# A change to a kernel

A Trainium2 kernel in raw Bass. Each change is traced through the code before it is run; then its result is given, and at the end why.

## The inputs

From the reference program:

~~~python
kernel_name = 'mk_decoder_preln_d1_seqx_r2_f2e85b'
~~~

The reference program's inputs, by name, type and shape:

~~~text
x: float32 [2, 2048, 512]
ctx_1024: float32 [2, 154, 512]
mask_BxS2_bf0: bool [2, 154]
L0_attn_w_qkv: float32 [1536, 512]
L0_attn_w_out: float32 [512, 512]
L0_xattn_Wq: float32 [512, 512]
L0_xattn_bq: float32 [512]
L0_xattn_Wk: float32 [512, 512]
L0_xattn_bk: float32 [512]
L0_xattn_Wv: float32 [512, 512]
L0_xattn_bv: float32 [512]
L0_xattn_Wo: float32 [512, 512]
L0_xattn_bo: float32 [512]
L0_ffn_index_b: int32 [1024]
L0_ffn_index_t: int32 [1024]
L0_ffn_sw1: float32 [256, 512]
L0_ffn_sb1: float32 [256]
L0_ffn_sw2: float32 [256, 512]
L0_ffn_sb2: float32 [256]
L0_ffn_sw3: float32 [512, 256]
L0_ffn_sb3: float32 [512]
L0_ffn_s_ln_g: float32 [256]
L0_ffn_s_ln_b: float32 [256]
L0_ffn_sg_w: float32 [1, 512]
L0_ffn_sg_b: float32 [1]
L0_ffn_eg_w: float32 [8, 512]
L0_ffn_eg_b: float32 [8]
L0_ffn_exp_bias: float32 [8]
L0_ffn_ew1: float32 [8, 256, 512]
L0_ffn_eb1: float32 [8, 256]
L0_ffn_ew2: float32 [8, 256, 512]
L0_ffn_eb2: float32 [8, 256]
L0_ffn_ew3: float32 [8, 512, 256]
L0_ffn_eb3: float32 [8, 512]
L0_ffn_sel_ln_g: float32 [256]
L0_ffn_sel_ln_b: float32 [256]
~~~

## The kernel

This version passes the check below. Parts that the changes do not touch are left out, as marked.

~~~python
from contextlib import ExitStack
import concourse.bass as bass
from concourse import mybir
ALU = mybir.AluOpType
ACT = mybir.ActivationFunctionType
AX = mybir.AxisListType
F32 = mybir.dt.float32
F32R = mybir.dt.float32r
BF16 = mybir.dt.bfloat16
I32 = mybir.dt.int32
P = 128
B, S, D = 2, 2048, 512
H, HD = 16, 32
DC = D // P
BLK = 512
TPB = BLK // P
NBLK = B * S // BLK
# ... lines 18 to 25 left out
E = 8
# ... lines 27 to 29 left out
    def sem(name):
        taken.append(nc.alloc_semaphore(prefix + name))
        return taken[-1]
# ... lines 33 to 39 left out
def project_qkv(nc, x_rows, wqk_t, wv_t, eye, q_hi, q_lo, k_hi, k_lo, v_rows, ctx_t, wk_t, xv_t, bk_cols, bv,
                pad, pad_cols, causal_q, causal_k, xk_parts, xv_rows, bias_rows, bias_scaled, mask_q, mask_k):
    with ExitStack() as ctx:
        sb = lambda name, shape, dt=F32: ctx.enter_context(nc.sbuf_tensor(name, shape, dt))
        sem = stage_semaphores(nc, ctx, "a_")
# ... lines 45 to 90 left out
        w_loaded = [sem(f"w_loaded{n}") for n in range(3)]
# ... lines 92 to 94 left out
        consts = sem("consts")
# ... lines 96 to 100 left out
        x_blocks = x_rows.rearrange("(n t p) d -> n p t d", t=TPB, p=P)
        v_blocks = v_rows.rearrange("(n t p) d -> n p t d", t=TPB, p=P)
# ... lines 103 to 109 stand in the diff
            body(NBLK // 2 - 1, 1, True)
        def first(i, u):
            return isinstance(i, int) and i == 0 and u == 0
# ... lines 113 to 115 left out
        with nc.Block() as block:
            @block.sync
            def _(sp):
# ... lines 119 to 130 left out
                for n, source in enumerate((wqk_t[:, 0:D], wqk_t[:, D:2 * D], wv_t)):
                    sp.dma_start(WEIGHTS[n][0], weight_rows(source)).then_inc(w_loaded[n], 16)
# ... lines 133 to 142 left out
                sp.dma_start(bias_rows.unsqueeze(0), bias_row[0:1]).then_inc(ctx_stored, 16)
# ... lines 144 to 164 left out
                for name in stored:
                    sp.wait_ge(stored[name], 16 * NBLK)
                sp.wait_ge(ctx_stored, 16 * (3 * (P // HD) + 5))
            @block.gpsimd
            def _(pool):
                pool.memset(minus_half[:], -0.5).then_inc(consts, 1)
                pool.wait_ge(consts, 1)
# ... lines 172 to 177 left out
                    pool.tensor_copy(kt_h[:, b], kt[:, b]).then_inc(k_high, 1)
                for b in range(B):
# ... lines 180 to 186 stand in the diff
                def norm(i, u):
                    dve.wait_ge(x_loaded[u], i * 16 + 16)
                    for t in range(TPB):
                        dve.bn_stats(stats[:, t], x_in[:, u, t]).then_inc(stats_done, 1)
                    dve.wait_ge(stats_done, count(i, u, TPB, TPB))
                    dve.sem_inc(stats_seen, 1)
                    for t in range(TPB):
                        dve.bn_aggr(moments[:, t], stats[:, t]).then_inc(moments_done, 1)
                    dve.wait_ge(moments_done, count(i, u, TPB, TPB))
                    dve.tensor_scalar(var_eps[:], moments[:, :, 1], EPS, None, ALU.add).then_inc(eps_added, 1)
                    dve.wait_ge(rstd_done, count(i, u, 1, 1))
                    if not first(i, u):
                        dve.wait_ge(xt_in_psum, count(i, u, TPB, 0))
                    for t in range(TPB):
                        dve.tensor_scalar(x_norm[:, t], x_in[:, u, t], moments[:, t, 0:1], rstd[:, t:t + 1],
                                          ALU.subtract, ALU.mult).then_inc(normed, 1)
                def transposed(i, u):
                    for t in range(TPB):
                        dve.wait_ge(xt_high, count(i, u, TPB, t + 1))
                        dve.tensor_tensor(xt_l[:, u, :, t * P:(t + 1) * P], ps_t[:, t % 2],
                                          xt_h[:, u, :, t * P:(t + 1) * P].bitcast(F32),
                                          ALU.subtract).then_inc(xt_low, 1)
                def group(i, u, g):
# ... lines 210 to 212 left out
                    dve.tensor_tensor(qk_l_out[:, g], ps_g[:, g % 4], qk_h_out[:, g].bitcast(F32),
                                      ALU.subtract).then_inc(group_low, 1)
# ... lines 215 to 244 left out
                for n, (raw, high, low) in enumerate(WEIGHTS):
                    dve.wait_ge(w_high, n + 1)
                    dve.tensor_tensor(low, raw, high.bitcast(F32), ALU.subtract).then_inc(w_low, 1)
# ... lines 248 to 251 left out
            def _(act):
                def transposed(i, u):
                    for t in range(TPB):
                        act.wait_ge(xt_in_psum, count(i, u, TPB, t + 1))
                        act.activation(xt_h[:, u, :, t * P:(t + 1) * P], ps_t[:, t % 2], ACT.Copy).then_inc(xt_high, 1)
# ... lines 257 to 277 left out
                for c in range(DC):
                    act.wait_ge(ctx_k_done, c + 1)
                    act.activation(kt[:, :, c], ps_x[:, c % 2, 0:B * SC].rearrange("p (b k) -> p b k", b=B), ACT.Identity,
                                   bias=bk_sb[:, c:c + 1]).then_inc(k_biased, 1)
# ... lines 282 to 348 left out
def self_attention(nc, q_hi, q_lo, k_hi, k_lo, v_rows, eye, attn_t, k_stack, v_sb, wo_t, wq_t, next_w, next_raw, next_h, next_l, next_a,
                   dens_rows, recip_rows):
    HEADS = 4
# ... lines 352 to 380 left out
    with ExitStack() as ctx:
        sb = lambda name, shape, dt=F32: ctx.enter_context(nc.sbuf_tensor(name, shape, dt))
        sem = stage_semaphores(nc, ctx, "b_")
# ... lines 384 to 401 left out
        ps_d = ctx.enter_context(nc.psum_tensor("ps_d", [P, BLK], F32))
# ... lines 403 to 456 left out
        with nc.Block() as block:
            @block.sync
            def _(sp):
# ... lines 460 to 497 left out
                def load_ahead(i, w, last):
                    c, n = w // BPB, w % BPB
                    if last and c == 1:
                        if n == 0:
                            sp.wait_ge(next_w_copied, 32)
                            for n in range(2):
                                sp.dma_start(next_raw[:, n], weight_rows(next_w[n])).then_inc(next_w_loaded, 16)
                            sp.wait_ge(pv_done, at(i, BPB - 1, KT, KT))
                            sp.dma_start(next_a, attn_t.rearrange("b (c p) (n k) -> b n p c k", p=P, k=BLK)[0, 0])\
                              .then_inc(next_a_loaded, 16)
                    elif c == 1 or i > 0:
                        behind = (i, BPB - 1) if c else (i - 1, UPB - 1)
                        if n < 2:
                            load_k(2 * i + 1 + c, 1 - c, range(2 * n, 2 * n + 2))
                        elif n == 2:
                            sp.wait_ge(pv_done, at(*behind, KT, KT))
                            load_v(2 * i + 1 + c, 1 - c)
                def body(i, last):
# ... lines 516 to 524 stand in the diff
                load_q(0, 0, 0)
                load_k(0, 0)
# ... lines 527 to 773 left out
            def _(act):
# ... lines 775 to 806 left out
                def body(i, last):
                    for w in range(UPB):
                        one = after(i, w)
                        for k in range(KT):
# ... lines 811 to 820 left out
                            if last and w == UPB - 2 and k in (4, 11):
                                n = (4, 11).index(k)
                                act.wait_ge(next_w_loaded, 32)
                                act.activation(next_h[:, n], next_raw[:, n], ACT.Copy).then_inc(next_high, 1)
# ... lines 825 to 832 left out
def attention_to_queries(nc, x_rows, attn_t, w_h, w_l, first_a, bq_cols, eye, x1_rows, q_parts,
                         q_out):
    with ExitStack() as ctx:
        sb = lambda name, shape, dt=F32: ctx.enter_context(nc.sbuf_tensor(name, shape, dt))
        sem = stage_semaphores(nc, ctx, "c_")
# ... lines 838 to 855 left out
        small_loaded, consts = sem("small_loaded"), sem("consts")
# ... lines 857 to 871 left out
        def first(i, u):
            return isinstance(i, int) and i == 0 and u == 0
        def final_pair(i):
            return isinstance(i, int) and i == NBLK // 2 - 1
        def count(i, u, per, c):
            return i * (2 * per) + (u * per + c)
# ... lines 878 to 884 stand in the diff
            body(NBLK // 2 - 1, 1, True)
        def store_part(engine, i, u, s, heads, stored):
            for j in heads:
                engine.dma_start(q_blocks[2 * i + u][s, j], q_out[j * HD:(j + 1) * HD, u, s].bitcast(F32)).then_inc(stored, 16)
        stats_seen = sem("stats_seen")
        with nc.Block() as block:
            @block.sync
            def _(sp):
                def load_x(n, slot):
                    sp.dma_start(x_in[:, slot], x_blocks[n]).then_inc(x_loaded[slot], 16)
                def load_a(n, slot):
                    sp.dma_start(a_raw[:, slot], a_blocks[n // BPB, n % BPB]).then_inc(a_loaded[slot], 16)
# ... lines 897 to 906 stand in the diff
                store_x1(0, 0)
                load(2, 0)
                def body(i, u, last):
                    if not last:
                        i2, u2 = (i, 1) if u == 0 else (i + 1, 0)
                        store_x1(i2, u2)
                        if not (final_pair(i) or (isinstance(i, int) and i == NBLK // 2 - 2 and u == 1)):
                            load(2 * i2 + (u2 + 2), u2)
                    sp.wait_ge(group_high, count(i, u, DC, DC))
                    store_part(sp, i, u, 0, range(4), q_stored[u])
                    if not last:
                        sp.wait_ge(group_low, count(i, u, DC, DC))
# ... lines 919 to 925 stand in the diff
                    body(i, 0, False)
                    body(i, 1, i == NBLK // 2 - 1)
                for s in range(2):
                    sp.wait_ge(x1_stored[s], 16 * NBLK // 2)
                sp.wait_ge(q_stored[0], 16 * Q_DMAS * NBLK // 2)
                sp.wait_ge(q_stored[1], 16 * Q_DMAS * NBLK // 2 - 32)
                sp.wait_ge(last_stored, 32)
            @block.gpsimd
# ... lines 934 to 940 stand in the diff
                store_part(pool, NBLK // 2 - 1, 1, 1, range(2, 4), last_stored)
            @block.vector
            def _(dve):
                def split(i, u):
                    dve.wait_ge(a_high, count(i, u, 1, 1))
                    if not (isinstance(i, int) and i == 0):
                        dve.wait_ge(proj_done, count(i, u, TPB, -TPB))
                    raw = first_a if first(i, u) else a_raw[:, u]
                    dve.tensor_tensor(a_l[:, u], raw, a_h[:, u].bitcast(F32), ALU.subtract).then_inc(a_low, 1)
                def residual(i, u):
                    dve.wait_ge(x_loaded[u], i * 16 + 16)
                    if not (isinstance(i, int) and i == 0):
                        dve.wait_ge(x1_stored[u], i * 16)
                    for t in range(TPB):
                        dve.wait_ge(proj_done, count(i, u, TPB, t + 1))
                        dve.tensor_tensor(x1[:, u, t], ps_p[:, t % 2], x_in[:, u, t], ALU.add).then_inc(resid_done, 1)
# ... lines 957 to 962 stand in the diff
                    dve.sem_inc(stats_seen, 1)
                    for t in range(TPB):
                        dve.bn_aggr(moments[:, t], stats[:, t]).then_inc(moments_done, 1)
                    dve.wait_ge(moments_done, count(i, u, TPB, TPB))
                    dve.tensor_scalar(var_eps[:], moments[:, :, 1], EPS, None, ALU.add).then_inc(eps_added, 1)
                def norm(i, u):
                    dve.wait_ge(rstd_done, count(i, u, 1, 1))
                    if not first(i, u):
                        dve.wait_ge(xt_in_psum, count(i, u, TPB, 0))
                    for t in range(TPB):
                        dve.tensor_scalar(x_norm[:, t], x1[:, u, t], moments[:, t, 0:1], rstd[:, t:t + 1],
                                          ALU.subtract, ALU.mult).then_inc(normed, 1)
                def transposed(i, u, tiles):
                    for t in tiles:
                        dve.wait_ge(xt_high, count(i, u, TPB, t + 1))
                        dve.tensor_tensor(xt_l[:, u, :, t * P:(t + 1) * P], ps_t[:, t % 2],
                                          xt_h[:, u, :, t * P:(t + 1) * P].bitcast(F32), ALU.subtract).then_inc(xt_low, 1)
# ... lines 980 to 986 left out
                def body(i, u, last):
                    i2, u2 = (i, 1) if u == 0 else (i + 1, 0)
                    if not last:
                        if not first(i, u):
                            residual(i2, u2)
                        norm(i2, u2)
                    for g in range(DC):
                        group(i, u, g)
                        if g == 1 and not (last or final_pair(i)):
                            split(i + 1, u)
                        if g >= 2 and not last:
# ... lines 998 to 1004 stand in the diff
                transposed(0, 0, range(TPB))
                blocks(dve, body)
            @block.scalar
            def _(act):
                def split(i, u):
                    if not first(i, u):
                        act.wait_ge(a_loaded[u], i * 16 + 16 * u)
                    if not (isinstance(i, int) and i == 0):
                        act.wait_ge(proj_done, count(i, u, TPB, -TPB))
                    act.activation(a_h[:, u], first_a if first(i, u) else a_raw[:, u], ACT.Copy).then_inc(a_high, 1)
                def transposed(i, u, tiles):
                    for t in tiles:
                        act.wait_ge(xt_in_psum, count(i, u, TPB, t + 1))
                        act.activation(xt_h[:, u, :, t * P:(t + 1) * P], ps_t[:, t % 2], ACT.Copy).then_inc(xt_high, 1)
                def body(i, u, last):
                    if not (last or final_pair(i)):
                        split(i + 1, u)
                    for g in range(DC):
                        act.wait_ge(group_done, count(i, u, DC, g + 1))
                        if g == 0 and not (isinstance(i, int) and i == 0):
                            act.wait_ge(q_stored[u], i * (16 * Q_DMAS))
                        act.activation(q_out[:, u, 0, g], ps_g[:, g], ACT.Identity, bias=bq_sb[:, g:g + 1]).then_inc(group_high, 1)
# ... lines 1027 to 1034 stand in the diff
                store_part(act, NBLK // 2 - 1, 1, 1, range(2), q_stored[1])
            @block.tensor
            def _(pe):
                PARTS = ((0, 0), (0, 1), (1, 0))
                a, w, xt = (a_h, a_l), (w_h, w_l), (xt_h, xt_l)
                def project(i, u):
                    pe.wait_ge(a_low, count(i, u, 1, 1))
                    for t in range(TPB):
                        if not (first(i, u) and t < 2):
# ... lines 1044 to 1080 left out
                pe.wait_ge(small_loaded, 32)
                transposes(0, 0, range(TPB))
                blocks(pe, body)
def cross_attention(nc, q_parts, xk_parts, xv_rows, pad_row, pad_scaled, mask_q, mask_k, eye, eye_bf, attn_t, weights_ahead,
                    x1_rows, next_x, next_h, next_l):
    HEADS = 4
    QUADS = H // HEADS
    UNITS = NBLK * QUADS
    with ExitStack() as ctx:
        sb = lambda name, shape, dt=F32: ctx.enter_context(nc.sbuf_tensor(name, shape, dt))
        sem = stage_semaphores(nc, ctx, "d_")
# ... lines 1092 to 1095 left out
        TILES = HEADS * 2
# ... lines 1097 to 1124 left out
        ps_d = ctx.enter_context(nc.psum_tensor("xps_d", [P, BLK], F32))
# ... lines 1126 to 1155 left out
        with nc.Block() as block:
# ... lines 1157 to 1382 left out
            def _(act):
# ... lines 1384 to 1389 left out
                def exponentials(u, t):
# ... lines 1391 to 1393 left out
                    bias = {} if causal(u) else {"bias": pad_bias[:, batch(u), t % 2:t % 2 + 1]}
# ... lines 1395 to 1409 left out
                for u in range(UNITS + 1):
# ... lines 1411 to 1417 left out
                    if u == UNITS - 1:
                        act.wait_ge(next_loaded, 128)
                        act.activation(next_h, ahead_raw[:].rearrange("p a c d -> p (a c) d"), ACT.Copy).then_inc(next_high, 1)
                    if exists(u - 1):
                        sums_out(u - 1)
def shared_feed_forward(nc, x1_rows, attn_t, first_x, a_h, a_l, w_h, w_l, w3_h, w3_l, bo, b12, b3, gamma, beta, eye,
                        h_rows, shared_rows, out_rows):
    with ExitStack() as ctx:
        sb = lambda name, shape, dt=F32: ctx.enter_context(nc.sbuf_tensor(name, shape, dt))
        sem = stage_semaphores(nc, ctx, "e_")
        bias_raw = sb("e_bias_raw", [1, 2 * D])
        bias_rows = sb("e_bias_rows", [P, 2 * D], F32R)
# ... lines 1430 to 1458 left out
        w_loaded, bias_high, bias_low, consts = (sem(n) for n in ("w_loaded", "bias_high", "bias_low", "consts"))
        loaded = [sem(f"block_loaded{s}") for s in range(2)]
        LOADS = 2
        bo_loaded, bo_added, a_high, a_low = (sem(n) for n in ("bo_loaded", "bo_added", "a_high", "a_low"))
# ... lines 1463 to 1477 left out
        def first(i, u):
            return isinstance(i, int) and i == 0 and u == 0
        def final_pair(i):
            return isinstance(i, int) and i == NBLK // 2 - 1
# ... lines 1482 to 1484 left out
            return i * (2 * per) + (u * per + c)
# ... lines 1486 to 1492 stand in the diff
            body(NBLK // 2 - 1, 1, True)
        stats_seen = sem("stats_seen")
        z_stats_seen = sem("z_stats_seen")
        with nc.Block() as block:
            @block.sync
            def _(sp):
                def load(n, u):
                    sp.dma_start(a_raw[:, u], a_blocks[n // BPB, n % BPB]).then_inc(loaded[u], 16)
                    sp.dma_start(x_in[:, u], x1_blocks[n]).then_inc(loaded[u], 16)
                sp.dma_start(bo_all[:], bo.partition_broadcast(P)).then_inc(bo_loaded, 16)
                for dst, src in ((ident[:], eye), (bias_raw[:, 0:D], b12.unsqueeze(0)), (bias_raw[:, D:2 * D], b3.unsqueeze(0)),
                                 (gamma_all[:], gamma.partition_broadcast(P)),
                                 (beta_all[:], beta.partition_broadcast(P))):
                    sp.dma_start(dst, src).then_inc(w_loaded, 16)
                load(1, 1)
                def advance(i, u, more):
                    if more:
                        sp.wait_ge(resid_done, count(i, u, TPB, TPB))
                        load(2 * i + (u + 2), u)
                    sp.wait_ge(normed, count(i, u, TPB, TPB))
                    sp.dma_start(h_blocks[2 * i + u], h_out[:, u]).then_inc(h_stored[u], 16)
                def body(i, u, last):
                    if not last:
                        i2, u2 = following(i, u)
                        advance(i2, u2, not (final_pair(i) or (isinstance(i, int) and i == NBLK // 2 - 2 and u == 1)))
# ... lines 1518 to 1520 left out
                    sp.dma_start(out_blocks[2 * i + u], out_sb[:]).then_inc(out_stored, 16)
# ... lines 1522 to 1528 stand in the diff
                    body(i, 0, False)
                    body(i, 1, i == NBLK // 2 - 1)
                for s in range(2):
                    sp.wait_ge(h_stored[s], 16 * NBLK // 2)
                sp.wait_ge(shared_stored, 16 * NBLK)
                sp.wait_ge(out_stored, 16 * NBLK)
            @block.gpsimd
            def _(pool):
                def add_bias(i, u):
                    if not first(i, u):
                        pool.wait_ge(loaded[u], i * (16 * LOADS) + 16 * LOADS * u)
                    rows = first_x if first(i, u) else x_in[:, u]
                    for t in range(TPB):
                        pool.tensor_tensor(rows[:, t], rows[:, t], bo_all[:], ALU.add).then_inc(bo_added, 1)
# ... lines 1543 to 1554 left out
                def body(i, u, last):
                    z_affine(i, u)
                    if not last:
                        rsqrt(*following(i, u), 0)
# ... lines 1559 to 1572 stand in the diff
                rsqrt(0, 0, 1)
                add_bias(0, 1)
                blocks(pool, body)
            @block.vector
            def _(dve):
                dve.sem_inc(a_low, 1)
                def split(i, u):
                    dve.wait_ge(a_high, count(i, u, 1, 1))
                    if not first(i, u):
                        dve.wait_ge(proj_done, count(i, u, TPB, 0))
                    dve.tensor_tensor(a_l[:], a_raw[:, u], a_h[:].bitcast(F32), ALU.subtract).then_inc(a_low, 1)
                def residual(i, u, tiles):
                    rows = first_x if first(i, u) else x_in[:, u]
                    for t in tiles:
                        dve.wait_ge(bo_added, count(i, u, TPB, t + 1))
                        dve.wait_ge(proj_done, count(i, u, TPB, t + 1))
                        dve.tensor_tensor(x2[:, u, t], ps_p[:, t % 2], rows[:, t], ALU.add).then_inc(resid_done, 1)
                def residual_stats(i, u, half):
                    for t in range(2 * half, 2 * half + 2):
                        dve.wait_ge(resid_done, count(i, u, TPB, t + 1))
                        dve.bn_stats(stats[:, t], x2[:, u, t]).then_inc(stats_done, 1)
                    dve.wait_ge(stats_done, count(i, u, TPB, 2 * half + 2))
                    dve.sem_inc(stats_seen, 1)
                    for t in range(2 * half, 2 * half + 2):
                        dve.bn_aggr(moments[:, t], stats[:, t]).then_inc(moments_done, 1)
                    dve.wait_ge(moments_done, count(i, u, TPB, 2 * half + 2))
                    dve.tensor_scalar(var_eps[:, 2 * half:2 * half + 2], moments[:, 2 * half:2 * half + 2, 1], EPS, None, ALU.add)\
                       .then_inc(eps_added, 1)
                def norm(i, u, half):
                    dve.wait_ge(rstd_done, count(i, u, 2, half + 1))
                    if not first(i, u):
                        dve.wait_ge(xt_in_psum, count(i, u, TPB, 0))
                    if not (isinstance(i, int) and i == 0):
                        dve.wait_ge(h_stored[u], i * 16)
                    for t in range(2 * half, 2 * half + 2):
                        dve.tensor_scalar(h_out[:, u, t], x2[:, u, t], moments[:, t, 0:1], rstd[:, t:t + 1],
                                          ALU.subtract, ALU.mult).then_inc(normed, 1)
                def transposed(i, u, tiles):
                    for t in tiles:
                        dve.wait_ge(xt_high, count(i, u, TPB, t + 1))
                        dve.tensor_tensor(xt_l[:, u, :, t * P:(t + 1) * P], ps_t[:, t % 2],
                                          xt_h[:, u, :, t * P:(t + 1) * P].bitcast(F32), ALU.subtract).then_inc(xt_low, 1)
                def gate(i, u, last):
# ... lines 1616 to 1632 left out
                    for t in range(TPB):
                        dve.tensor_scalar(gated[:, t], gated[:, t], z_moments[:, t, 0:1], z_rstd[:, t:t + 1],
                                          ALU.subtract, ALU.mult).then_inc(z_normed, 1)
# ... lines 1636 to 1644 left out
                def body(i, u, last):
# ... lines 1646 to 1661 left out
                    if not last:
                        norm(*following(i, u), 1)
# ... lines 1664 to 1668 left out
                    if not last:
                        if not final_pair(i):
# ... lines 1671 to 1688 stand in the diff
                def split(i, u):
                    act.wait_ge(loaded[u], i * (16 * LOADS) + 16 * LOADS * u)
                    if not first(i, u):
                        act.wait_ge(proj_done, count(i, u, TPB, 0))
                    act.activation(a_h[:], a_raw[:, u], ACT.Copy).then_inc(a_high, 1)
                def transposed(i, u, tiles):
                    for t in tiles:
                        act.wait_ge(xt_in_psum, count(i, u, TPB, t + 1))
                        act.activation(xt_h[:, u, :, t * P:(t + 1) * P], ps_t[:, t % 2], ACT.Copy).then_inc(xt_high, 1)
                def body(i, u, last):
# ... lines 1699 to 1701 left out
                    for t in range(TPB + 1):
                        if t < TPB:
                            act.wait_ge(zt_in_psum, count(i, u, TPB, t + 1))
                            act.activation(zt_h[:, t], ps_z[:, t % 2, 0:HF], ACT.Copy).then_inc(zt_high, 1)
                        if t == TPB - 1 and not last:
                            transposed(*following(i, u), range(2))
                        if t:
                            if t == 1 and not first(i, u):
                                act.wait_ge(shared_stored, count(i, u, 16, 0))
                            act.wait_ge(down_done, count(i, u, TPB, t))
                            act.activation(shared_out[:, t - 1], ps_f[:, (t - 1) % 2], ACT.Copy).then_inc(shared_done, 1)
                    if not last:
                        transposed(*following(i, u), range(2, TPB))
# ... lines 1715 to 1720 stand in the diff
            @block.tensor
            def _(pe):
                PARTS = ((0, 0), (0, 1), (1, 0))
                a, w, w3, xt, zt = (a_h, a_l), (w_h, w_l), (w3_h, w3_l), (xt_h, xt_l), (zt_h, zt_l)
                def project(i, u, tiles):
                    pe.wait_ge(a_low, count(i, u, 1, 1))
                    for t in tiles:
                        if not (first(i, u) and t < 2):
# ... lines 1729 to 1799 left out
                pe.wait_ge(w_loaded, 5 * 16)
                transposes(0, 0, range(TPB))
                pe.wait_ge(bias_low, 1)
                pe.wait_ge(consts, 5)
                blocks(pe, body)
def selected_experts(nc, h_rows, shared_rows, out_rows, index_b, index_t, gate_t, gate_bias, exp_bias,
                     w12_t, w3_t, bias, gamma, beta, eye, before, ramp, slot_table):
    MT = M // P
    TILES = MT + E - 1
# ... lines 1809 to 1812 left out
    with ExitStack() as ctx:
        sb = lambda name, shape, dt=F32: ctx.enter_context(nc.sbuf_tensor(name, shape, dt))
        sem = stage_semaphores(nc, ctx, "f_")
# ... lines 1816 to 1823 left out
        biased, at_max = sb("biased", [P, MT, E]), sb("at_max", [P, MT, E])
# ... lines 1825 to 1827 left out
        one_hot, picked = sb("one_hot", [P, MT, E]), sb("picked", [P, MT, E])
        top_score = sb("top_score", [P, MT])
        before_sb, ones_sb = sb("before_sb", [P, P]), sb("f_ones", [P, P])
        sums = [sb(f"f_sums{n}", [P, 4 + MT, E]) for n in range(4)]
        tile_sums = [sb(f"f_tile_sums{n}", [P, 4 + E]) for n in range(4)]
        place = sb("place", [P, MT, E])
# ... lines 1834 to 1840 stand in the diff
        shared_in = sb("shared_in", [P, 2, D])
# ... lines 1842 to 1848 stand in the diff
        z_stats, z_moments = sb("f_z_stats", [P, 2, 6]), sb("f_z_moments", [P, 2, 2])
# ... lines 1850 to 1852 left out
        ps_u = ctx.enter_context(nc.psum_tensor("f_ps_u", [P, 2, D], F32))
        ps_d = ctx.enter_context(nc.psum_tensor("f_ps_d", [P, 2, D], F32))
        ps_z = ctx.enter_context(nc.psum_tensor("f_ps_z", [P, 2, D], F32))
        idx_loaded, small_loaded, ident_loaded = sem("idx_loaded"), sem("small_loaded"), sem("ident_loaded")
        w12_loaded, w3_loaded = sem("w12_loaded"), sem("w3_loaded")
        consts, blanked, cleared = sem("consts"), sem("blanked"), sem("cleared")
# ... lines 1859 to 1862 left out
        counted, placed, mapped, scattered_slots, slots_loaded = (
            sem(n) for n in ("counted", "placed", "mapped", "scattered_slots", "slots_loaded"))
        tile_gathered = [sem(f"tile_gathered{b}") for b in range(RING)]
        shared_gathered = [sem(f"shared_gathered{b}") for b in range(2)]
        out_gathered = [sem(f"out_gathered{s}") for s in range(TILES)]
        xt_in_psum, xt_copied, up_done, silu_done, gated_done, stats_done, moments_done, eps_added = (
            sem(n) for n in ("xt_in_psum", "xt_copied", "up_done", "silu_done", "gated_done", "stats_done",
                             "moments_done", "eps_added"))
# ... lines 1871 to 1876 stand in the diff
            @block.sync
            def _(sp):
# ... lines 1879 to 1881 left out
                sp.dma_start(gate[:], gate_t.rearrange("(c p) n -> p c n", p=P)).then_inc(small_loaded, 16)
                sp.dma_start(gate_bias_all[:], gate_bias.partition_broadcast(P)).then_inc(small_loaded, 16)
                sp.dma_start(exp_bias_all[:], exp_bias.partition_broadcast(P)).then_inc(small_loaded, 16)
                sp.dma_start(ramps[:], ramp).then_inc(small_loaded, 16)
# ... lines 1886 to 1892 stand in the diff
                for e in range(E):
                    sp.dma_start(w12[:, e], w12_t[e].rearrange("(c p) n -> p c n", p=P)).then_inc(w12_loaded, 16)
                for e in range(E):
# ... lines 1896 to 1899 left out
            def _(pool):
                def rows_of(s):
                    return bass.IndirectOffsetOnAxis(slots[:, s, 0:1].bitcast(I32), axis=0)
# ... lines 1903 to 1922 left out
                                            bounds_check=B * S - 1, oob_is_err=False).then_inc(scattered, 16)
# ... lines 1924 to 1934 stand in the diff
                    pool.indirect_dma_start(slot_table, bass.IndirectOffsetOnAxis(slot_i[:, m:m + 1], axis=0),
# ... lines 1936 to 1946 left out
                pool.wait_ge(small_loaded, 16 * SMALL)
# ... lines 1948 to 1971 left out
                pool.wait_ge(scattered, 16 * TILES)
            @block.vector
            def _(dve):
# ... lines 1975 to 1991 left out
                dve.wait_ge(small_loaded, 16 * SMALL)
# ... lines 1993 to 2016 left out
                dve.tensor_tensor(top_score[:], scores[:, :, 0], top_score[:], ALU.subtract).then_inc(routed, 1)
# ... lines 2018 to 2020 left out
                dve.tensor_copy(sums[0][:, 4:], totals).then_inc(mapped, 1)
                for n, step in enumerate((1, 2, 4)):
                    dve.wait_ge(mapped, n + 1)
                    dve.tensor_tensor(sums[n + 1][:, 4:], sums[n][:, 4:], sums[n][:, 4 - step:4 + MT - step], ALU.add)\
                       .then_inc(mapped, 1)
                dve.wait_ge(mapped, 4)
                counts = sums[3][:, 3 + MT]
                dve.tensor_tensor(over[:], counts.unsqueeze(2).to_broadcast([P, E, 8]),
                                  token_ramp.unsqueeze(1).to_broadcast([P, E, 8]), ALU.is_gt).then_inc(mapped, 1)
                dve.wait_ge(mapped, 5)
                dve.tensor_reduce(tile_sums[0][:, 4:], over[:], AX.X, ALU.add).then_inc(mapped, 1)
                for n, step in enumerate((1, 2, 4)):
                    dve.wait_ge(mapped, n + 6)
                    dve.tensor_tensor(tile_sums[n + 1][:, 4:], tile_sums[n][:, 4:], tile_sums[n][:, 4 - step:4 + E - step],
                                      ALU.add).then_inc(mapped, 1)
                within = ps_u[:, 0, 0:MT * E].rearrange("p (m e) -> p m e", e=E)
                dve.tensor_tensor(place[:], within, sums[3][:, 3:3 + MT], ALU.add).then_inc(mapped, 1)
                dve.wait_ge(mapped, 10)
                dve.scalar_tensor_tensor(out=place[:], in0=over_tiles(tile_sums[3][:, 3:3 + E]), scalar=float(P),
                                         in1=place[:], op0=ALU.mult, op1=ALU.add).then_inc(mapped, 1)
                dve.wait_ge(mapped, 11)
                dve.tensor_tensor(place[:], place[:], one_hot[:], ALU.mult).then_inc(mapped, 1)
                dve.wait_ge(mapped, 12)
                dve.tensor_reduce(slot_f[:], place[:], AX.X, ALU.add).then_inc(mapped, 1)
                dve.wait_ge(mapped, 13)
# ... lines 2046 to 2052 left out
                dve.tensor_tensor(past[:], tiles_ramp[:, 0:TILES].unsqueeze(2).to_broadcast([P, TILES, E]),
                                  tile_sums[3][:, 4:].unsqueeze(1).to_broadcast([P, TILES, E]), ALU.is_ge).then_inc(mapped, 1)
                dve.wait_ge(mapped, 14)
                dve.tensor_reduce(expert_f[:], past[:], AX.X, ALU.add).then_inc(mapped, 1)
                dve.wait_ge(mapped, 15)
                dve.tensor_scalar(expert_f[:], expert_f[:], float(E - 1), None, ALU.min).then_inc(mapped, 1)
                dve.wait_ge(mapped, 16)
# ... lines 2060 to 2066 stand in the diff
                        one = z_stats[:, s % 2]
                        dve.wait_ge(silu_done, s + 1)
                        dve.tensor_tensor(gated[:, s % RING], ps_u[:, s % 2, HF:D], gated[:, s % RING], ALU.mult)\
# ... lines 2070 to 2083 left out
                        dve.tensor_scalar(gated[:, s % RING], gated[:, s % RING], z_moments[:, s % 2, 0:1],
                                          z_rstd[:, s % 2:s % 2 + 1], ALU.subtract, ALU.mult).then_inc(normed, 1)
                    if s:
                        k = s - 1
                        dve.wait_ge(down_done, k + 1)
                        dve.wait_ge(lessened, k + 1)
                        dve.scalar_tensor_tensor(out=acc[:, k], in0=ps_d[:, k % 2], scalar=slots[:, k, 1:2],
# ... lines 2091 to 2096 stand in the diff
                        act.wait_ge(logits_in_psum, m - 1)
                    act.activation(ht[:, m % 2], ps_t[:, m % 2], ACT.Copy).then_inc(ht_copied, 1)
# ... lines 2099 to 2102 left out
                def tile_in(s):
                    if s < TILES:
# ... lines 2105 to 2107 left out
                        act.activation(xt[:, s % 2], ps_t[:, s % 2], ACT.Copy).then_inc(xt_copied, 1)
                tile_in(0)
                tile_in(1)
                for s in STEPS:
                    if s < TILES:
# ... lines 2113 to 2115 left out
                        act.activation(gated[:, s % RING], ps_u[:, s % 2, 0:HF], ACT.Silu).then_inc(silu_done, 1)
# ... lines 2117 to 2125 left out
            def _(pe):
# ... lines 2127 to 2134 left out
                pe.wait_ge(small_loaded, 16 * SMALL)
                for m in range(MT):
# ... lines 2137 to 2140 left out
                        mm = pe.transpose(ps_t[:, m % 2, c], h_sel[:, m, c * P:(c + 1) * P], ident[:])
                    mm.then_inc(ht_in_psum, 1)
# ... lines 2143 to 2149 stand in the diff
                pe.matmul(ps_u[:, 1, 0:MT * E], ones_sb[:], choices, start=True, stop=True).then_inc(counted, 1)
                pe.wait_ge(mapped, 19)
                def tile_in(s):
                    if s < TILES:
# ... lines 2154 to 2160 left out
                        mm.then_inc(xt_in_psum, 1)
                def up(s, expert):
# ... lines 2163 to 2169 stand in the diff
                    mm.then_inc(up_done, 1)
                def down(s, expert):
# ... lines 2172 to 2178 stand in the diff
                    mm.then_inc(down_done, 1)
# ... lines 2180 to 2185 stand in the diff
                        experts.append(pe.value_load(expert_i[0:1, s:s + 1], min_val=0, max_val=E - 1))
# ... lines 2187 to 2196 left out
                    if s == 1:
                        pe.wait_ge(w3_loaded, 16 * E)
                    if s:
                        down(s - 1, experts[s - 1])
def decoder_layer(nc, x_rows, wqk_t, wv_t, wo_t, ctx_t, xwq_t, xwk_t, xwv_t, xwo_t, xbq_cols, xbk_cols, xbv, xbo,
# ... lines 2202 to 2234 left out
    with ExitStack() as ctx:
        parts = lambda name, shape: (ctx.enter_context(nc.sbuf_tensor(name + "_h", shape, F32R)),
                                     ctx.enter_context(nc.sbuf_tensor(name + "_l", shape, F32R)))
# ... lines 2238 to 2248 left out
def kernel(**inputs):
# ... lines 2250 to 2257 left out
    arrays = dict(
# ... lines 2259 to 2268 left out
        shared_b12=np.concatenate([a["L0_ffn_sb1"], a["L0_ffn_sb2"]]),
# ... lines 2270 to 2272 left out
        gate_t=np.concatenate([a["L0_ffn_sg_w"], a["L0_ffn_eg_w"]]).T,
        gate_bias=np.concatenate([a["L0_ffn_sg_b"], a["L0_ffn_eg_b"]]), exp_bias=a["L0_ffn_exp_bias"],
        expert_w12_t=np.concatenate([a["L0_ffn_ew1"], a["L0_ffn_ew2"]], axis=1).transpose(0, 2, 1),
        expert_w3_t=a["L0_ffn_ew3"].transpose(0, 2, 1),
        expert_bias=np.concatenate([a["L0_ffn_eb1"], a["L0_ffn_eb2"], a["L0_ffn_eb3"]], axis=1),
        expert_gamma=a["L0_ffn_sel_ln_g"], expert_beta=a["L0_ffn_sel_ln_b"],
        eye=np.eye(P, dtype=np.float32),
# ... lines 2280 to 2286 stand in the diff
    args = [nc.dram_tensor("in_" + name, value.shape, mybir.dt.from_np(value.dtype), kind="ExternalInput").ap()
# ... lines 2288 to 2292 left out
~~~

## The check

Each version is built for the chip and then run in the instruction-level simulator with its race detector on. The run must end, and the outputs must be finite and agree with the reference within bounds. A version can fail by a data race, a semaphore race, a deadlock, NaN or inf, wrong values, a read of memory that it has not written, or a refusal by the build. The simulator fills memory that was never written with NaN and refuses most reads of bytes that still belong to an earlier tile. The race detector takes semaphore waits and drains, with what follows from them, as order. Queue order serves between TensorE's matmuls and transposes, except in the row-tile case below; on another engine it does not order a compute instruction's write after an earlier compute instruction's read, whatever the distance. It also counts as data races, when nothing orders them, two engines on one PSUM bank and 32-partition quadrant, reads included; two matmuls from different row tiles of one tiling mode into one bank and quadrant; and two Pool instructions in which different Q7 cores both read or both write the same 16 partitions, the cores being counted from each operand's start partition. A wait on an engine's compute instruction covers its earlier compute instructions. Most reads of SBUF or PSUM bytes last written under another tensor's name are refused, padding included.

## Change 1, to the kernel above

~~~diff
--- before.py
+++ after.py
@@ -103,7 +103,7 @@
         def blocks(engine, body):
             body(0, 0, False)
             body(0, 1, False)
-            with engine.Fori(1, NBLK // 2 - 1) as i:
+            for i in range(1, NBLK // 2 - 1):
                 body(i, 0, False)
                 body(i, 1, False)
             body(NBLK // 2 - 1, 0, False)
@@ -180,7 +180,7 @@
                     pool.wait_ge(k_high, b + 1)
                     pool.tensor_tensor(kt_l[:, b], kt[:, b], kt_h[:, b].bitcast(F32), ALU.subtract).then_inc(k_low, 1)
                 rsqrt(1)
-                with pool.Fori(2, NBLK) as n:
+                for n in range(2, NBLK):
                     rsqrt(n)
             @block.vector
             def _(dve):
@@ -516,9 +516,9 @@
                     for w in range(UPB):
                         if not begins(i, w):
                             reciprocals(*unit_before(i, w))
-                        load_ahead(i, w, last)
                         if not begins(i, w):
                             store(*unit_before(i, w))
+                        load_ahead(i, w, last)
                         if not last or w < BPB:
                             sp.wait_ge(item_done, items(i, w, item(i, w, KT - 1, HEADS - 1) + 1))
                             load_q(i * UPB + (w + 4), w % 4, w % BPB)
@@ -878,7 +878,7 @@
         def blocks(engine, body):
             body(0, 0, False)
             body(0, 1, False)
-            with engine.Fori(1, NBLK // 2 - 1) as i:
+            for i in range(1, NBLK // 2 - 1):
                 body(i, 0, False)
                 body(i, 1, False)
             body(NBLK // 2 - 1, 0, False)
@@ -897,10 +897,11 @@
                 def load(n, slot):
                     load_a(n, slot)
                     load_x(n, slot)
+                load_a(1, 1)
                 load_x(0, 0)
+                load_x(1, 1)
                 sp.dma_start(ident[:], eye).then_inc(small_loaded, 16)
                 sp.dma_start(bq_sb[:], bq_cols).then_inc(small_loaded, 16)
-                load(1, 1)
                 def store_x1(i, u):
                     sp.wait_ge(resid_done, count(i, u, TPB, TPB))
                     sp.dma_start(x1_blocks[2 * i + u], x1[:, u]).then_inc(x1_stored[u], 16)
@@ -919,7 +920,7 @@
                         store_part(sp, i, u, 1, range(4), q_stored[u])
                 body(0, 0, False)
                 body(0, 1, False)
-                with sp.Fori(1, NBLK // 2 - 2) as i:
+                for i in range(1, NBLK // 2 - 2):
                     body(i, 0, False)
                     body(i, 1, False)
                 for i in range(NBLK // 2 - 2, NBLK // 2):
@@ -934,7 +935,7 @@
             def _(pool):
                 pool.memset(minus_half[:], -0.5).then_inc(consts, 1)
                 pool.wait_ge(consts, 1)
-                with pool.Fori(0, NBLK) as n:
+                for n in range(0, NBLK):
                     pool.wait_ge(eps_added, n + 1)
                     pool.tensor_tensor(rstd[:], var_eps[:], minus_half[:], ALU.pow).then_inc(rstd_done, 1)
                 pool.wait_ge(group_low, NBLK * DC)
@@ -957,6 +958,8 @@
                         if t:
                             dve.wait_ge(resid_done, count(i, u, TPB, t))
                             dve.bn_stats(stats[:, t - 1], x1[:, u, t - 1]).then_inc(stats_done, 1)
+                        if first(i, u) and t == 1:
+                            split(0, 1)
                     dve.wait_ge(resid_done, count(i, u, TPB, TPB))
                     dve.bn_stats(stats[:, TPB - 1], x1[:, u, TPB - 1]).then_inc(stats_done, 1)
                     dve.wait_ge(stats_done, count(i, u, TPB, TPB))
@@ -998,7 +1001,6 @@
                             transposed(i2, u2, range(2 * g - 4, 2 * g - 2))
                 split(0, 0)
                 residual(0, 0)
-                split(0, 1)
                 dve.wait_ge(small_loaded, 32)
                 norm(0, 0)
                 residual(0, 1)
@@ -1027,8 +1029,8 @@
                         if g >= 2 and not last:
                             transposed(*((i, 1) if u == 0 else (i + 1, 0)), range(2 * g - 4, 2 * g - 2))
                 split(0, 0)
+                split(0, 1)
                 act.wait_ge(small_loaded, 32)
-                split(0, 1)
                 transposed(0, 0, range(TPB))
                 blocks(act, body)
                 act.wait_ge(group_low, NBLK * DC)
@@ -1486,7 +1488,7 @@
         def blocks(engine, body):
             body(0, 0, False)
             body(0, 1, False)
-            with engine.Fori(1, NBLK // 2 - 1) as i:
+            for i in range(1, NBLK // 2 - 1):
                 body(i, 0, False)
                 body(i, 1, False)
             body(NBLK // 2 - 1, 0, False)
@@ -1522,7 +1524,7 @@
                 advance(0, 0, True)
                 body(0, 0, False)
                 body(0, 1, False)
-                with sp.Fori(1, NBLK // 2 - 2) as i:
+                for i in range(1, NBLK // 2 - 2):
                     body(i, 0, False)
                     body(i, 1, False)
                 for i in range(NBLK // 2 - 2, NBLK // 2):
@@ -1559,14 +1561,14 @@
                         rsqrt(*following(i, u), 1)
                         if not final_pair(i):
                             add_bias(i + 1, u)
-                pool.wait_ge(bo_loaded, 16)
-                add_bias(0, 0)
                 pool.memset(bias_rows[:].bitcast(F32), 0.0).then_inc(consts, 1)
                 pool.memset(ones_rows[:].bitcast(F32), 0.0).then_inc(consts, 1)
                 pool.memset(minus_half[:], -0.5).then_inc(consts, 1)
                 pool.wait_ge(consts, 3)
                 for row in (0, 32):
                     pool.memset(ones_rows[row:row + 1].bitcast(F32), 1.0).then_inc(consts, 1)
+                pool.wait_ge(bo_loaded, 16)
+                add_bias(0, 0)
                 pool.wait_ge(consts, 5)
                 pool.wait_ge(w_loaded, 5 * 16)
                 rsqrt(0, 0, 0)
@@ -1671,18 +1673,16 @@
                             split(i + 1, u)
                 residual(0, 0, range(2))
                 residual_stats(0, 0, 0)
-                residual(0, 0, range(2, TPB))
-                residual_stats(0, 0, 1)
-                norm(0, 0, 0)
-                norm(0, 0, 1)
-                dve.wait_ge(w_loaded, 5 * 16)
-                dve.wait_ge(consts, 3)
-                dve.tensor_copy(bias_rows[0:1], bias_raw[:]).then_inc(bias_high, 1)
+                residual(0, 0, (2,))
                 dve.wait_ge(bias_high, 1)
                 dve.tensor_tensor(bias_rows[32:33], bias_raw[:], bias_rows[0:1].bitcast(F32), ALU.subtract)\
                    .then_inc(bias_low, 1)
+                residual(0, 0, (3,))
+                norm(0, 0, 0)
+                residual_stats(0, 0, 1)
+                norm(0, 0, 1)
+                transposed(0, 0, range(TPB))
                 split(0, 1)
-                transposed(0, 0, range(TPB))
                 blocks(dve, body)
             @block.scalar
             def _(act):
@@ -1715,6 +1715,9 @@
                         if not final_pair(i):
                             split(i + 1, u)
                 act.sem_inc(a_high, 1)
+                act.wait_ge(w_loaded, 5 * 16)
+                act.wait_ge(consts, 3)
+                act.activation(bias_rows[0:1], bias_raw[:], ACT.Copy).then_inc(bias_high, 1)
                 split(0, 1)
                 transposed(0, 0, range(TPB))
                 blocks(act, body)
@@ -1834,7 +1837,8 @@
         slot_f, slot_i = sb("slot_f", [P, MT]), sb("slot_i", [P, MT], I32)
         over, past = sb("over", [P, E, 8]), sb("past", [P, TILES, E])
         expert_f, expert_i = sb("expert_f", [P, TILES]), sb("expert_i", [P, TILES], I32)
-        chosen, chosen_all = sb("chosen", [P, TILES]), sb("chosen_all", [E, TILES, P])
+        BIAS_ROWS = 32 + E
+        chosen, chosen_all = sb("chosen", [P, TILES]), sb("chosen_all", [BIAS_ROWS, TILES, P], F32R)
         payload, blank, slots = sb("payload", [P, MT, 4]), sb("blank", [P, TILES, 4], I32), sb("slots", [P, TILES, 4])
         acc = sb("acc", [P, TILES, D])
         h_in = sb("h_in", [P, RING, D])
@@ -1842,7 +1846,7 @@
         xt = sb("f_xt", [P, 2, DC, P])
         w12 = sb("f_w12", [P, E, DC, D])
         w3 = sb("f_w3", [P, E, HC, D])
-        bias_sb = sb("f_bias", [E, 2 * D])
+        bias_raw, bias_rows = sb("f_bias", [E, 2 * D]), sb("f_bias_rows", [BIAS_ROWS, 2 * D], F32R)
         gamma_all, beta_all = sb("f_gamma_all", [P, HF]), sb("f_beta_all", [P, HF])
         ident = sb("f_identity", [P, P])
         gated = sb("f_gated", [P, RING, HF])
@@ -1871,6 +1875,7 @@
         rstd_done, normed, scaled, z_ready, zt_in_psum, zt_copied, down_done, lessened, acc_done, scattered = (
             sem(n) for n in ("rstd_done", "normed", "scaled", "z_ready", "zt_in_psum", "zt_copied", "down_done",
                              "lessened", "acc_done", "scattered"))
+        bias_high, bias_low = sem("bias_high"), sem("bias_low")
         stats_seen = sem("stats_seen")
         SMALL = 8
         with nc.Block() as block:
@@ -1886,7 +1891,7 @@
                 sp.dma_start(before_sb[:], before).then_inc(small_loaded, 16)
                 sp.dma_start(gamma_all[:], gamma.partition_broadcast(P)).then_inc(small_loaded, 16)
                 sp.dma_start(beta_all[:], beta.partition_broadcast(P)).then_inc(small_loaded, 16)
-                sp.dma_start(bias_sb[:], bias).then_inc(small_loaded, 16)
+                sp.dma_start(bias_raw[:], bias).then_inc(small_loaded, 16)
                 sp.wait_ge(consts, 1)
                 sp.dma_start(slot_table.rearrange("(p j) c -> p j c", p=P), blank[:].bitcast(F32)).then_inc(blanked, 16)
                 sp.wait_ge(h_gathered[MT - 1], 16)
@@ -1924,11 +1929,12 @@
                 pool.memset(blank[:], NO_ROW).then_inc(consts, 1)
                 pool.memset(minus_half[:], -0.5).then_inc(consts, 1)
                 pool.memset(ones_sb[:], 1.0).then_inc(consts, 1)
+                pool.memset(bias_rows[:].bitcast(F32), 0.0).then_inc(consts, 1)
                 pool.wait_ge(idx_done, 5)
                 for m in range(MT):
                     pool.indirect_dma_start(h_sel[:, m], None, h_rows,
                                             bass.IndirectOffsetOnAxis(row_idx[:, m:m + 1], axis=0)).then_inc(h_gathered[m], 16)
-                pool.wait_ge(consts, 3)
+                pool.wait_ge(consts, 4)
                 pool.wait_ge(blanked, 16)
                 pool.wait_ge(placed, 4)
                 for m in range(MT):
@@ -2060,7 +2066,11 @@
                 dve.tensor_copy(expert_i[:], expert_f[:]).then_inc(mapped, 1)
                 dve.tensor_scalar(chosen[:], expert_f[:], lane, None, ALU.is_equal).then_inc(mapped, 1)
                 dve.wait_ge(mapped, 18)
-                dve.tensor_copy(chosen_all[:], chosen[0:E].unsqueeze(2).to_broadcast([E, TILES, P])).then_inc(mapped, 1)
+                dve.tensor_copy(chosen_all[:], chosen[0:BIAS_ROWS].unsqueeze(2).to_broadcast([BIAS_ROWS, TILES, P]))\
+                   .then_inc(mapped, 1)
+                dve.wait_ge(bias_high, 1)
+                dve.tensor_tensor(bias_rows[32:32 + E], bias_raw[:], bias_rows[0:E].bitcast(F32), ALU.subtract)\
+                   .then_inc(bias_low, 1)
                 dve.wait_ge(slots_loaded, 16)
                 for s in STEPS:
                     if s < TILES:
@@ -2091,6 +2101,9 @@
                                                  in1=acc[:, k], op0=ALU.mult, op1=ALU.add).then_inc(acc_done, 1)
             @block.scalar
             def _(act):
+                act.wait_ge(small_loaded, 16 * SMALL)
+                act.wait_ge(consts, 4)
+                act.activation(bias_rows[0:E], bias_raw[:], ACT.Copy).then_inc(bias_high, 1)
                 for m in range(MT):
                     act.wait_ge(ht_in_psum, m + 1)
                     if m >= 2:
@@ -2143,7 +2156,7 @@
                     if m:
                         logits_of(m - 1)
                 logits_of(MT - 1)
-                pe.wait_ge(consts, 3)
+                pe.wait_ge(consts, 4)
                 pe.wait_ge(routed, 6)
                 choices = one_hot[:].rearrange("p m e -> p (m e)")
                 pe.matmul(ps_u[:, 0, 0:MT * E], before_sb[:], choices, start=True, stop=True)
@@ -2163,7 +2176,7 @@
                     pe.wait_ge(xt_copied, s + 1)
                     if s >= 2:
                         pe.wait_ge(gated_done, s - 1)
-                    pe.matmul(ps_u[:, s % 2], chosen_all[:, s], bias_sb[:, 0:D], start=True, stop=False)
+                    pe.matmul(ps_u[:, s % 2], chosen_all[:, s], bias_rows[:, 0:D], start=True, stop=False)
                     for c in range(DC):
                         mm = pe.matmul(ps_u[:, s % 2], xt[:, s % 2, c], w12[:, bass.ds(expert, 1), c],
                                        start=False, stop=(c == DC - 1))
@@ -2172,7 +2185,7 @@
                     pe.wait_ge(zt_copied, s + 1)
                     if s >= 2:
                         pe.wait_ge(acc_done, s - 1)
-                    pe.matmul(ps_d[:, s % 2], chosen_all[:, s], bias_sb[:, D:2 * D], start=True, stop=False)
+                    pe.matmul(ps_d[:, s % 2], chosen_all[:, s], bias_rows[:, D:2 * D], start=True, stop=False)
                     for c in range(HC):
                         mm = pe.matmul(ps_d[:, s % 2], zt[:, s % 2, c], w3[:, bass.ds(expert, 1), c],
                                        start=False, stop=(c == HC - 1))
@@ -2180,6 +2193,7 @@
                 tile_in(0)
                 tile_in(1)
                 pe.wait_ge(w12_loaded, 16 * E)
+                pe.wait_ge(bias_low, 1)
                 experts = []
                 for s in STEPS:
                     if s < TILES:
@@ -2280,7 +2294,7 @@
         eye_bits=np.eye(P, dtype=np.uint16) * np.uint16(0x3F80),
         before=np.triu(np.ones((P, P), np.float32), 1),
         ramp=np.concatenate([np.tile(np.concatenate([np.arange(16), P * np.arange(8), E - np.arange(E)]), (P, 1)),
-                             np.arange(P)[:, None]], axis=1).astype(np.float32),
+                             np.arange(P)[:, None] % 32], axis=1).astype(np.float32),
     )
     arrays = {name: np.ascontiguousarray(value) for name, value in arrays.items()}
     nc = bacc.Bacc("TRN2", target_bir_lowering=False, num_devices=1)
~~~

### Trace

1. The hunks, in order.
- `project_qkv`: `engine.Fori` and `pool.Fori` become Python loops.
- `self_attention` SP: `load_ahead` moves behind `store`.
- `attention_to_queries`: loops unrolled; `load_a(1, 1)` and `load_x(1, 1)` go ahead of the `small_loaded` DMAs; DVE `split(0, 1)` moves into `residual(0, 0)` at t = 1; ACT `split(0, 1)` moves ahead of the `small_loaded` wait. Touches `a_h`, `a_l`, `a_high`, `a_low`.
- `shared_feed_forward`: loops unrolled; Pool `add_bias(0, 0)` moves behind the memsets; DVE prologue reordered; the copy into `bias_rows[0:1]` moves from DVE to ACT. Touches `stats`, `moments`, `var_eps`, `bias_high`.
- `selected_experts`: `chosen_all` becomes `[40, TILES, P]` F32R; `bias_raw` and `bias_rows [40, 1024]` replace `bias_sb`; new `bias_high`, `bias_low`; a fourth `consts` memset; waits on `consts` 3 become 4; bias matmuls read `bias_rows`.
- `kernel`: lane column becomes `arange(P) % 32`.

2. Unrolling makes `i` an int in the middle trips. NBLK = 8, so `blocks` runs i = 1, 2 in the loop. `first` needs i = 0, `final_pair` needs i = 3, so both stay false. On SP, `range(1, 2)` gives i = 1 only, and `i == NBLK // 2 - 2` needs 2. The `i == 0` tests stay false. Counts are unchanged, for example `count(2, 1, 4, 4)` = 16 + 8 = 24.

3. `load_ahead` behind `store`: do its DMAs lose a wait? They now follow every wait they followed before plus those of `store`. Does `store` lose one? It no longer follows `sp.wait_ge(pv_done, ...)` or `next_w_copied` of the same unit. `store` handles the unit before; its body is left out. `next_a` reads `attn_t[0, 0]`, and more stores are now issued before it. A deadlock would need `store` to wait on work that needs this unit's `load_ahead`; its `load_k` and `load_v` serve chunk `2 * i + 1 + c`, a later one, and ACT waits for `next_w_loaded` only at `w == UPB - 2`.

4. `attention_to_queries` loads. `a_loaded[1]`, `x_loaded[0]`, `x_loaded[1]` each get one increment of 16, as before. ACT `split(0, 1)` waits `a_loaded[1] >= 16` and uses no bias or identity, so passing `small_loaded` costs nothing; `bq_sb` is read later, behind `act.wait_ge(small_loaded, 32)`.

5. DVE `split(0, 1)` inside `residual(0, 0)`: it waits `a_high >= count(0, 1, 1, 1)` = 2, met by ACT's second copy, which depends only on the DMA. It writes `a_l[:, 1]` for the first time and raises `a_low` to 2, the value `project(0, 1)` waits for. It touches neither `x1` nor `stats`; the `resid_done` waits around it remain. `residual(0, 1)` has `first` false, so the split is emitted once.

6. Pool in `shared_feed_forward`. `consts` still counts 1, 2, 3, a wait, then 4, 5. `add_bias(0, 0)` keeps `pool.wait_ge(bo_loaded, 16)`. It works on `first_x` and `bo_all`, which the `ones_rows` memsets just ahead do not touch.

7. The moved copy. ACT waits `w_loaded >= 80` (all five DMAs, `bias_raw` among them) and `consts >= 3` (zeroing of `bias_rows`) before writing row 0. DVE loses both waits. Is its subtract still ordered? `dve.wait_ge(bias_high, 1)` follows ACT's copy, which follows both waits, so the read of `bias_raw` and the write of row 32 are covered. Both inputs start at partition 0. No other DVE instruction uses `w_loaded` data.

8. The DVE prologue. New order: `residual(0,0,0..1)`, `residual_stats(0,0,0)`, tile 2, subtract, tile 3, `norm(0,0,0)`, `residual_stats(0,0,1)`, `norm(0,0,1)`.
- `resid_done` rises 1 to 4 in tile order; `residual_stats(…,1)` waits 3 and 4.
- `norm(0,0,0)` waits `rstd_done >= 1`. Pool's `rsqrt(0, 0, 0)` sits behind `w_loaded`, and half 0 of `var_eps` is already produced (`eps_added` 1). The body of `rsqrt` is left out. `norm(0,0,0)` reads `moments[:, 0:2]`, covered by `moments_done >= 2`; half 1 then writes `stats` and `moments` 2 and 3, disjoint slices.
- `normed` rises 1 to 4 in tile order, and PE's `transposes(0, 0)` waits for it tile by tile.

9. `transposed(0, 0)` ahead of `split(0, 1)` on DVE: a cycle? DVE needs `xt_high`, from ACT after its `split(0, 1)`, which needs `loaded[1] >= 32` and `proj_done >= 4`. PE reaches 4 once `ps_p` slots are freed by tiles 0 and 1. PE then runs `transposes(0, 0)` before `blocks`, by the printed tail, and `a_low >= 2` belongs to `project(0, 1)`. The PE lines between are left out; the printed tail shows no use of `a_low` 2 before the transposes. DVE's split still waits `a_high >= 2` and `proj_done >= 4` before writing `a_l`.

10. `selected_experts`, writers of `bias_rows`. Pool zeroes all 40 rows, raising `consts` to 4. ACT waits `small_loaded >= 128` and `consts >= 4`, then writes rows 0 to 7. DVE waits `bias_high >= 1`, reads `bias_raw` and rows 0 to 7 (both from partition 0, no split quadrant), and writes rows 32 to 39, starting on a quadrant. Rows 8 to 31 hold zero under this name. PE waits `bias_low >= 1` before the first `up`. SMALL stays 8, since one DMA replaced one.

11. The two Pool memsets side by side, `ones_sb` and `bias_rows`: different tensors, both counted from partition 0, so core k writes partitions 16k onward in each. `sp.wait_ge(consts, 1)` is still met by `blank`, the first. ACT's new wait on `consts` 4 cannot cycle: the memsets precede `pool.wait_ge(idx_done, 5)`. Any other wait on `consts` in left-out lines is for a value of 3 or less from the same queue.

12. Values. With lane = p % 32, `chosen[p, s]` is 1 where `expert_f` equals p % 32. For expert 3, rows 3 and 35 are 1; rows 8 to 31 have lanes above E − 1 = 7 and are 0. The matmul sums high row e and low row 32 + e, which is the bias. `chosen[0:40]` is written on all 128 partitions, and `mapped >= 18` orders it before the broadcast copy, which raises `mapped` to 19 for `pe.wait_ge(mapped, 19)`. Whether `lane` feeds the token payload in lines 1975 to 2052 is not visible; the only printed use is the `is_equal`.

13. Operands and space. Both bias-matmul operands are F32R with 40 rows from partition 0, into one bank of 512 columns with `start=True`; the F32 matmuls that follow accumulate in the same bank in queue order, from the same row position 0. F32R is written by ACT and DVE and loaded by no DMA, so no cast on an SP queue arises. `chosen_all` keeps its bytes per partition; `bias_rows` adds 1024 × 4 = 4096 bytes. `w12` is 64 KiB, but the stage total cannot be formed from the printed lines.

14. Weighing. No printed line shows a missing order, a cycle or a wrong count. The riskiest new access is the DVE subtract in `shared_feed_forward`, which lost two waits and is closed by `dve.wait_ge(bias_high, 1)`; next is PE's read of `bias_rows`, closed by `pe.wait_ge(bias_low, 1)`. Open points lie in unseen lines: other uses of `lane`, SBUF room, the body of `store`. The forecast is a pass.

Verdict before the run: it passes the check (chance of passing: 66 in 100).

### Result

The version failed with a data race.

~~~text
RaceCondition: Serialization hazard (Pool instruction with Q7 core 0 writing SBUF partitions 32-47 then Pool instruction with Q7 core 2 writing SBUF partitions 32-47): the earlier instruction is Pool instruction #503 and engine Pool is only synchronized with Pool instructions through #501 when the current instruction issues; two Q7 cores both reading, or both writing, the same 16 SBUF partitions at the same time can corrupt data and hang the Pool engine (seen on trn2 hardware). Make the Pool engine wait for the earlier instruction's completion before it issues the current one.
Earlier instruction:
I-33124 :  PL Memset out=[dt.float32@e_ones_rows_set+4096:[[128, 1], [1, 128]]] mode=Const constant=1065353216  update:S[e_consts]++1
Current instruction:
I-33126 :  PL TensorTensor wait:S[e_bo_loaded]>=16 out=[dt.float32@first_x1_set:[[2048, 128], [1, 512]]] in=[dt.float32@first_x1_set:[[2048, 128], [1, 512]], dt.float32@bo_all_set:[[512, 128], [1, 512]]] op=AluOpType.add  update:S[e_bo_added]++1
~~~

## Trying a fix

The message names Pool #503, the memset of `ones_rows[32:33]`, the second trip of `for row in (0, 32)`. Cores are counted from the operand's start partition, so core 0 writes partitions 32-47. The current instruction is the first tensor_tensor of `add_bias(0, 0)`: `rows[:, t]` starts at partition 0, so core 2 writes partitions 32-47. `pool.wait_ge(consts, 3)` covers Pool only through #501, and `bo_loaded` counts a DMA. Different tensors do not help, because the hazard is over partitions. Moving `add_bias(0, 0)` behind the memsets but ahead of `pool.wait_ge(consts, 5)` set this off. A repair must wait for both row memsets before the add. The existing wait, moved up, supplies it and keeps the new order. The other new Pool memset, of `bias_rows` in `selected_experts`, starts at partition 0 like its neighbours.

~~~diff
--- before.py
+++ after.py
@@ -1568,7 +1568,7 @@
                 for row in (0, 32):
                     pool.memset(ones_rows[row:row + 1].bitcast(F32), 1.0).then_inc(consts, 1)
+                pool.wait_ge(consts, 5)
                 pool.wait_ge(bo_loaded, 16)
                 add_bias(0, 0)
-                pool.wait_ge(consts, 5)
                 pool.wait_ge(w_loaded, 5 * 16)
                 rsqrt(0, 0, 0)
~~~

With `consts` at 5, both row memsets are complete before any core starts the add, and the five increments all precede the wait in Pool's own queue, so no cycle arises. No count or allocation changes, and later Pool work remains behind the wait. The remaining risk is a fault this one hid: the reordered DVE prologue, or, in `selected_experts`, the 40-row bias matmuls and likely other uses of `lane` in left-out lines. These weigh less than the clear cure. Chance of passing: 82 in 100.

The patched version passed the check.

The pass confirms that this wait closes the reported hazard and that no second fault shows in the simulator; the patched version was not run on a chip. It cures the fault, moving one wait and giving up only the overlap of the add with the row memsets. "A repair must wait for both row memsets" is too strong: the row-0 memset writes through core 0, as the add does there. "The other new Pool memset" is also inexact: the row memsets stood in the kernel before the change, and the memset of `bias_rows` in `selected_experts` is the only one that the change adds. No other printed place needs mending.

## Why change 1 failed

The deciding rule is in the check's description: different Q7 cores, counted from each operand's start partition, may not both write the same 16 partitions without a wait or an explicit drain between the two instructions. Before the change, `add_bias(0, 0)` preceded the memsets and was covered by `pool.wait_ge(consts, 3)`, while `pool.wait_ge(consts, 5)` directly followed the row memsets. The Trainium skill, "GPSIMD Engine Reference", agrees that consecutive Pool instructions are no barrier between cores.

The trace in hindsight. Step 6 went wrong. It looked at the right neighbours and closed with "It works on `first_x` and `bo_all`, which the `ones_rows` memsets just ahead do not touch." That is true of the bytes, but it assumed that disjoint tensors need no order on Pool. Step 11 applied the test by start partition to `ones_sb` and `bias_rows`; step 6 did not apply it.

The printed hunk was enough: `for row in (0, 32):` gives a memset starting at partition 32, and in the failing version `pool.wait_ge(consts, 5)` stood after `add_bias(0, 0)`, no longer directly behind the memsets. Step 14 therefore ranked the wrong access as riskiest, and its "No printed line shows a missing order" is false. The last sentence of step 11, on `consts` waits in left-out lines, was a guess. The trace named no second fault, and the pass of the patched version shows none.

To carry over. If different cores, counted from those starts, both read or both write the same 16 partitions, check that a wait on the earlier instruction, or on a Pool compute instruction after it, or a wait from which that follows, or an explicit drain, stands between the two.
